# Attention prologue reordered: the first five value projections staged in banks VO and OT, with the PE, DVE, Pool and sync-queue start-up sequences rearranged around them

A Trainium2 kernel in raw Bass, reviewed for correctness before it was run.

## The reference

~~~python
import numpy as np
import jax
import jax.numpy as jnp
def _softmax(x, axis=-1):
    return jax.nn.softmax(x, axis=axis)
def _gelu(x):
    return jax.nn.gelu(x, approximate=True)
def _silu(x):
    return jax.nn.silu(x)
def _sigmoid(x):
    return jax.nn.sigmoid(x)
def _layernorm(x, axis=-1, eps=1e-05):
    m = jnp.mean(x, axis=axis, keepdims=True)
    v = jnp.var(x, axis=axis, keepdims=True)
    return (x - m) / jnp.sqrt(v + eps)
def _scatter_add(tgt, idx, src, axis=0):
    return tgt.at[idx].add(src)
def _segment_sum(src, seg, n):
    return jax.ops.segment_sum(src, seg, n)
kernel_name = 'mk_seq_postln_d1_jaxref_r4_80ed1f'
def setup_inputs(seed: int=0):
    np.random.seed(seed)
    _w = jnp.asarray
    def _L0_attn_setup():
        import jax, jax.numpy as jnp
        import numpy as np
        N_HEADS = 16
        WINDOW = 128
        EPS = 1e-06
        NEG_INF = -1e+30
        def _l2norm(t):
            n = jnp.sqrt(jnp.sum(t * t, axis=-1, keepdims=True))
            return t / jnp.maximum(n, EPS)
        key = jax.random.key(seed)
        ks = jax.random.split(key, 5)
        B, T, D = (2, 512, 256)
        scale = 1.0 / np.sqrt(D)
        return {'x': jax.random.normal(ks[0], (B, T, D), dtype=jnp.float32), 'Wq': jax.random.normal(ks[1], (D, D), dtype=jnp.float32) * scale, 'Wk': jax.random.normal(ks[2], (D, D), dtype=jnp.float32) * scale, 'Wv': jax.random.normal(ks[3], (D, D), dtype=jnp.float32) * scale, 'Wo': jax.random.normal(ks[4], (D, D), dtype=jnp.float32) * scale}
    _L0_attn_in = _L0_attn_setup()
    def _L0_ffn_setup():
        import jax, jax.numpy as jnp
        import numpy as np
        def _binarize(w):
            alpha = jax.lax.stop_gradient(jnp.mean(jnp.abs(w), axis=1, keepdims=True))
            bw = alpha * jnp.sign(w)
            return w + jax.lax.stop_gradient(bw - w)
        key = jax.random.key(seed)
        k1, k2, k3, k4, k5 = jax.random.split(key, 5)
        D, H = (256, 1024)
        x = jax.random.normal(k1, (64, 196, D), dtype=jnp.float32)
        w1 = jax.random.normal(k2, (H, D), dtype=jnp.float32) * 0.02
        b1 = jax.random.normal(k3, (H,), dtype=jnp.float32) * 0.02
        w2 = jax.random.normal(k4, (D, H), dtype=jnp.float32) * 0.02
        b2 = jax.random.normal(k5, (D,), dtype=jnp.float32) * 0.02
        return {'x': x, 'w1': w1, 'b1': b1, 'w2': w2, 'b2': b2}
    _L0_ffn_in = _L0_ffn_setup()
    _d = {'L0_attn_x': _L0_attn_in['x'], 'L0_attn_Wq': _L0_attn_in['Wq'], 'L0_attn_Wk': _L0_attn_in['Wk'], 'L0_attn_Wv': _L0_attn_in['Wv'], 'L0_attn_Wo': _L0_attn_in['Wo'], 'L0_ffn_w1': _L0_ffn_in['w1'], 'L0_ffn_b1': _L0_ffn_in['b1'], 'L0_ffn_w2': _L0_ffn_in['w2'], 'L0_ffn_b2': _L0_ffn_in['b2']}
    _x0 = _d['L0_attn_x']
    _d['L0_attn_x'] = jax.random.normal(jax.random.fold_in(jax.random.key(seed), 1), (1, 4096, 256), dtype=_x0.dtype)
    del _x0
    return _d
def reference(L0_attn_x, L0_attn_Wq, L0_attn_Wk, L0_attn_Wv, L0_attn_Wo, L0_ffn_w1, L0_ffn_b1, L0_ffn_w2, L0_ffn_b2):
    def _L0_attn_ref(x, Wq, Wk, Wv, Wo):
        import jax, jax.numpy as jnp
        import numpy as np
        N_HEADS = 16
        WINDOW = 128
        EPS = 1e-06
        NEG_INF = -1e+30
        def _l2norm(t):
            n = jnp.sqrt(jnp.sum(t * t, axis=-1, keepdims=True))
            return t / jnp.maximum(n, EPS)
        B, T, D = x.shape
        H, hd = (N_HEADS, D // N_HEADS)
        def proj(W):
            return jnp.einsum('btd,ed->bte', x, W).reshape(B, T, H, hd).transpose(0, 2, 1, 3)
        q = _l2norm(proj(Wq))
        k = _l2norm(proj(Wk))
        v = proj(Wv)
        attn = jnp.einsum('bhqd,bhkd->bhqk', q, k)
        pos = jnp.arange(T)
        rel = pos[None, :] - pos[:, None]
        mask = (rel < 0) | (rel >= WINDOW)
        base = jnp.linspace(0.0, 1.0, H, dtype=x.dtype)
        slopes = jnp.power(jnp.asarray(2.0, x.dtype), -(8.0 * base))
        alibi = -jnp.abs(rel).astype(x.dtype)[None, :, :] * slopes[:, None, None]
        bias = jnp.where(mask[None, :, :], jnp.asarray(NEG_INF, x.dtype), alibi)
        attn = jax.nn.softmax(attn + bias[None], axis=-1)
        out = jnp.einsum('bhqk,bhkd->bhqd', attn, v)
        out = out.transpose(0, 2, 1, 3).reshape(B, T, D)
        return jnp.einsum('btd,ed->bte', out, Wo)
    def _L0_ffn_ref(x, w1, b1, w2, b2):
        import jax, jax.numpy as jnp
        import numpy as np
        def _binarize(w):
            alpha = jax.lax.stop_gradient(jnp.mean(jnp.abs(w), axis=1, keepdims=True))
            bw = alpha * jnp.sign(w)
            return w + jax.lax.stop_gradient(bw - w)
        bw1 = _binarize(w1)
        h = jnp.einsum('bsd,hd->bsh', x, bw1) + b1
        h = jax.nn.gelu(h, approximate=False)
        bw2 = _binarize(w2)
        out = jnp.einsum('bsh,dh->bsd', h, bw2) + b2
        return out
    x = L0_attn_x
    x = _layernorm(x + _L0_attn_ref(x, L0_attn_Wq, L0_attn_Wk, L0_attn_Wv, L0_attn_Wo), axis=-1)
    x = _layernorm(x + _L0_ffn_ref(x, L0_ffn_w1, L0_ffn_b1, L0_ffn_w2, L0_ffn_b2), axis=-1)
    return x
_drawn_inputs = setup_inputs
def setup_inputs(seed=0):
    import zlib
    import numpy as np
    out = dict(_drawn_inputs(seed))
    spreads = {}
    factors = {'L0_ffn_b1': 8.0, 'L0_ffn_b2': 2.923}
    for name, (base, spread) in spreads.items():
        noise = np.random.default_rng([zlib.crc32(name.encode()), seed]).standard_normal(out[name].shape)
        drawn = base * np.exp(spread * noise) if base else spread * noise
        out[name] = jnp.asarray(drawn.astype(out[name].dtype))
    for name, factor in factors.items():
        out[name] = (out[name] * factor).astype(out[name].dtype)
    return out
~~~

## The kernel before

This version passed the check below.

Parts that the change does not touch are left out, as marked.

~~~python
import math
from contextlib import ExitStack
import numpy as np
import concourse.bass as bass
from concourse import mybir
F32 = mybir.dt.float32
F16 = mybir.dt.float16
I32 = mybir.dt.int32
ALU = mybir.AluOpType
ACT = mybir.ActivationFunctionType
AX = mybir.AxisListType
P = 128
D = 256
DC = D // P
T = 4096
NB = T // P
H = 16
HD = D // H
XS = 4
CH = 4
NC = H // CH
HID = 1024
HC = HID // P
GB = 4
NG = NB // GB
LATE = 7
Y_SCALE = 2.0 ** 11
NORM_EPS = 1e-6
LN_EPS = 1e-5
QK_SCALE = 2.0 ** 10
FADE_ZERO = 72
SLOPES = [2.0 ** (-8.0 * h / (H - 1)) for h in range(H)]
NORM_OPS = 6
WARM = 8
HEAD = 3
OWN_AT, NEAR_AT = (2, 3, 4, 5), (0, 1)
def head_of(c, hp, t):
    return CH * c + 2 * t + hp
SLOTS = [head_of(c, hp, t) for c in range(NC) for hp in range(2) for t in range(2)]
WO_SLOTS = [SLOTS[CH * (2 * half + k) + m] for k in range(DC) for m in range(CH) for half in range(2)]
def slope_parts(h):
    slope = float(np.float32(SLOPES[h]))
    unit = 2.0 ** (math.floor(math.log2(slope)) - 14)
    high = math.floor(slope / unit) * unit
    return high, slope - high
HIDDEN_BANKS = (2, 3, 4, 5, 6, 2, 3, 4, 7, 5, 6, 2, 3, 4, 7, 5)
FIRST_BANKS = (0, 2, 3, 4, 5, 6, 2, 3)
FIRST_BY_ACT = tuple(range(HC))
def hidden_bank(n, k, par):
    return FIRST_BANKS[k] if isinstance(n, int) and n == 0 else HIDDEN_BANKS[par * HC + k]
def high_count(n, k):
    if isinstance(n, int) and n == 0:
        return FIRST_BY_ACT.index(k) + 1
    return len(FIRST_BY_ACT) + n * HC - HC + k + 1
def bank_age(at):
    before = HIDDEN_BANKS + HIDDEN_BANKS[:at]
    return next(n for n in range(1, len(before) + 1) if before[-n] == HIDDEN_BANKS[at])
def count(sem_engine, sem, value):
    if isinstance(value, int) and value <= 0:
        return
    sem_engine.wait_ge(sem, value)
def norm_base(i, next3):
    return (i + 3) * NORM_OPS if next3 else NB * NORM_OPS + (i - NB + 3) * (NORM_OPS - 1) - 1
def norm_columns(next3, ln):
    return slice(0 if next3 else 2 * H, 2 * H + 1 if ln else 2 * H)
def build(nc, x, xT, wqkvT, woT, w1, w1T, b1c, w2T, b2, out):
    with ExitStack() as ctx:
        def sb(name, shape, dt=F32):
            return ctx.enter_context(nc.sbuf_tensor(name, shape, dt))
        def sem(name):
            return ctx.enter_context(nc.semaphore(name))
# ... lines 72 to 119 left out
               for at in (w12[:], prob[:, NEAR_AT[0]:NEAR_AT[1] + 1].rearrange("p s h q -> p s (h q)"))]
        bound = sb("bound", [P, HC])
        abs_bias = sb("abs_bias", [P, HC])
        bound1 = sb("bound1", [P, 1])
        bound_max = sb("bound_max", [1, 1])
        h_scale = sb("h_scale", [P, 1])
        h_unscale = sb("h_unscale", [P, 1])
        z = sb("z", [P, GB, D])
        resid_group = resid[:].rearrange("p (g b) d -> p g b d", b=GB)
        zstats = sb("zstats", [P, 6])
        last_stats = sb("last_stats", [P, 2, 6])
        zmv = sb("zmv", [P, 2, GB, 2])
        zrstd = sb("zrstd", [P, 2, GB])
        shift = sb("shift", [P, 2 * GB])
        fifth_shift = sb("fifth_shift", [P, 2])
        eps = sb("eps", [P, 1])
        ps = ctx.enter_context(nc.psum_tensor("ps", [P, 8, 512], F32))
        QK, VO, SC, OT = (0, 2), 1, 3, 7
        first_values = (ps[:, VO, 0:D], ps[:, OT, 0:D], ps[:, OT, D:2 * D])
        rden_in_psum = ps[:, VO, D + 192:D + 192 + H]
        late_rden = ps[:, VO, 0:H]
        parts_in_psum = tuple(ps[:, VO, D + 64 * n:D + 64 * n + 2 * H + 1] for n in range(3))
        def in_psum(i, next3):
            return next3 and (not isinstance(i, int) or i > -HEAD)
        def root_parts(i, next3):
            return parts_in_psum if in_psum(i, next3) else (half[:], nt_a[:], nt_b[:])
        ZBANKS, LAST_ZBANKS = (0, 1, 0, 1), (0, 1, 2, 3)
        LAST_HALVES = 3, 4
        turned_at, bound_at, mean_at = ps[0:1, VO, D:D + P], ps[:, VO, D + P:D + P + 1], ps[:, VO, 0:D]
        x_in = [sem(f"x_in_{n}") for n in range(XS)]
        wqk_in = [sem(f"wqk_in_{k}") for k in range(DC)]
        wv_in, wo_in = sem("wv_in"), sem("wo_in")
        first_resid = [sem("first_resid_pair"), sem("second_resid_pair")]
        w2_in, w1t_in, bias_in = sem("w2_in"), sem("w1t_in"), sem("bias_in")
        w1_in = sem("w1_in")
        consts = sem("consts")
        id_zero, idx_made, layout = sem("id_zero"), sem("idx_made"), sem("layout")
        id_made = sem("id_made")
        fade_made = sem("fade_made")
        qkproj_done, sq_done, ss_done, newton, qkn_done = (
            sem(n) for n in ("qkproj_done", "sq_done", "ss_done", "newton", "qkn_done"))
        first_high, first_low = sem("first_high"), sem("first_low")
        hi_done, lo_done, parts_ready = sem("hi_done"), sem("lo_done"), sem("parts_ready")
        qk_in = [sem("qk_in_even"), sem("qk_in_odd")]
        v_done, v_ready = sem("v_done"), sem("v_ready")
        s_done, exp_done, cut_ready = sem("s_done"), sem("exp_done"), sem("cut_ready")
        pv_done, sums_turned = sem("pv_done"), sem("sums_turned")
# ... lines 167 to 189 left out
        def _(sp):
            def load_block(n, slot):
                count(sp, v_done, n - XS + 1)
                sp.dma_start(xt[:, slot], xT[n]).then_inc(x_in[slot], 16)
                sp.dma_start(resid[:, n, :], x[n]).then_inc(x_in[slot], 16)
            def turn_parts(n, s):
                scored, doubled = (n - 2) * NC, n + 1
                if not isinstance(n, int):
                    scored, doubled = sp.to_reg(scored), sp.to_reg(doubled)
                sp.wait_ge(wv_in, 16)
                count(sp, s_done, scored)
                if isinstance(n, int) and n < HEAD:
                    sp.wait_ge(first_low, n + 1)
                sp.wait_ge(parts_ready, doubled)
                sp.dma_start_transpose(qkT[:, :, s, :],
                                       parts[:, s % 2].rearrange("p h a d -> p (h a d)")).then_inc(qk_in[s % 2], 16)
            sp.dma_start(wqkv[:, 0, 0:2 * D], wqkvT[:, 0, 0:2 * D]).then_inc(wqk_in[0], 16)
            for n in range(1, XS):
                sp.dma_start(xt[:, n], xT[n]).then_inc(x_in[n], 16)
            sp.dma_start(wqkv[:, :, 2 * D:3 * D], wqkvT[:, :, 2 * D:3 * D]).then_inc(wv_in, 16)
            sp.dma_start(w2_t, w2T).then_inc(w2_in, 16)
            for n in range(HEAD):
                load_block(XS + n, n)
                turn_parts(n, n)
            sp.dma_start(wo[:], woT).then_inc(wo_in, 16)
            turn_parts(3, 3)
            for n in range(2):
                sp.dma_start(resid[:, n, :], x[n]).then_inc(first_resid[0], 16)
            turn_parts(XS, 0)
            load_block(XS + 3, 3)
            for n in range(2, XS):
                sp.dma_start(resid[:, n, :], x[n]).then_inc(first_resid[1], 16)
            load_block(2 * XS, 0)
            for s in range(1, XS):
                turn_parts(XS + s, s)
                load_block(2 * XS + s, s)
            with sp.Fori(0, NB // XS - 5) as t:
                for s in range(XS):
                    turn_parts(t * XS + 2 * XS + s, s)
                    load_block(t * XS + 3 * XS + s, s)
            for dst, src in ((bias1, b1c), (bias2, b2)):
                sp.dma_start(dst[:], src).then_inc(bias_in, 16)
            for s in range(XS):
                cols = slice(s * HID // XS, s * HID // XS + HID // XS)
                turn_parts(NB - 3 * XS + s, s)
                load_block(NB - 2 * XS + s, s)
                sp.dma_start(w1_t[:, :, cols], w1T[:, :, cols]).then_inc(w1t_in, 16)
            for s in range(XS):
                rows = slice(s * HC // XS, s * HC // XS + HC // XS)
                turn_parts(NB - 2 * XS + s, s)
                load_block(NB - XS + s, s)
                sp.dma_start(w1_nat[:, rows, :], w1[:, rows, :]).then_inc(w1_in, 16)
            def turn_y(n, par):
                low, used = n * GB + GB, n * HC - HC
                if not isinstance(n, int):
                    low, used = sp.to_reg(low), sp.to_reg(used)
                sp.wait_ge(wv_in, 16)
# ... lines 247 to 277 left out
        def _(pe):
            def scores(i, c, par, slot, both):
                turned, taken = 8 * (i - par) + 16, i * NC + c - 1
                if not isinstance(i, int):
# ... lines 282 to 289 left out
                for t in range(2):
                    for hp in range(2):
                        row = slice(64 * hp, 64 * hp + 64)
                        queries = qkT[row, 2 * c + t]
                        for half, (first, last) in enumerate(windows):
# ... lines 295 to 300 left out
                            mm = nc.tensor.matmul(ps[keys, SC + 2 * (c % 2) + hp, 2 * P * t + first:2 * P * t + last],
                                                  qkT[row, H // 2 + 2 * c + t, slot, keys], moving,
                                                  start=True, stop=True)
                mm.then_inc(s_done, 1)
            def weighted_sum(q, c, slot, near=True, added_at=0):
                if c == 0:
                    pe.wait_ge(v_ready, q + 2 if near else NB)
                    count(pe, sums_turned, q)
                if c == added_at:
                    count(pe, resid_done, q - 1 if not isinstance(q, int) or q < NB - 2 else 0)
                if c % 2 == 0:
                    if near:
                        pe.wait_ge(cut_ready, (q + 1) * (NC // 2) + c // 2 + 1)
                    else:
                        pe.wait_ge(own_cut, c // 2 + 1)
                for n in range(2 if near else 1):
                    for m in range(CH):
                        if n == 0:
                            v, p = faded[:, 0, slot, CH * c + m, :], prob[:, OWN_AT[slot], CH * c + m, :]
                        else:
                            v, p = faded[:, 1, (slot + 1) % XS, CH * c + m, :], prob[:, NEAR_AT[(slot + 1) % 2], CH * c + m, :]
                        mm = nc.tensor.matmul(ps[32 * m:32 * m + HD + 1, OT, P * c:P * c + P], v, p,
                                              start=(n == 0), stop=(n == 1 or not near))
                if c == NC - 1:
                    mm.then_inc(pv_done, 1)
            def project_qk(n, slot):
                pe.wait_ge(x_in[slot], (n - slot) * (32 // XS) + 16)
                count(pe, qkn_done, n - 1)
                for k in range(DC):
                    mm = nc.tensor.matmul(ps[:, QK[slot % 2], :], xt[:, slot, k, :], wqkv[:, k, 0:2 * D],
                                          start=(k == 0), stop=(k == DC - 1))
                mm.then_inc(qkproj_done, 1)
            def first_value(n):
                pe.wait_ge(x_in[n], 16)
                for k in range(DC):
                    mm = nc.tensor.matmul(first_values[n], xt[:, n, k, :], wqkv[:, k, 2 * D:3 * D],
                                          start=(k == 0), stop=(k == DC - 1))
                mm.then_inc(v_done, 1)
            def project_v(n, slot, ahead=0):
                count(pe, v_ready, n)
                if not isinstance(n, int) or n < NB - 1:
                    pe.wait_ge(newton, norm_base(n - 2 + ahead, True) + NORM_OPS)
                count(pe, onorm_done, n - 3)
                for k in range(DC):
                    mm = nc.tensor.matmul(ps[:, VO, 0:D], xt[:, slot, k, :], wqkv[:, k, 2 * D:3 * D],
                                          start=(k == 0), stop=(k == DC - 1))
                mm.then_inc(v_done, 1)
            def project_out(q, par):
                pe.wait_ge(ot_ready, q + 1)
                pe.wait_ge(sums_turned, q + 2)
                for k in range(DC):
                    mm = nc.tensor.matmul(ps[:, OT, D * par:D * par + D], oT[:, par, k, :], wo[:, k, :],
                                          start=(k == 0), stop=(k == DC - 1))
                mm.then_inc(wo_done, 1)
            def project_late(q):
                pe.wait_ge(ot_ready, q + 1)
                pe.wait_ge(v_ready, NB)
                count(pe, resid_done, q if q > NB - 4 else 0)
                for k in range(DC):
                    mm = nc.tensor.matmul(ps[:, VO, D:2 * D], oT[:, q % 2, k, :], wo[:, k, :],
                                          start=(k == 0), stop=(k == DC - 1))
                mm.then_inc(wo_done, 1)
            def step(i, slot, out=True, pv=True, next1=True, next3=True, both=True, early=False,
                     amid=None, before_values=None, behind=None):
                par = slot % 2
                scores(i, 0, par, slot, both)
                scores(i, 1, par, slot, both)
                if amid:
                    amid()
# ... lines 370 to 383 left out
                if pv:
                    for c in range(NC):
                        weighted_sum(i - 2, c, (slot - 2) % XS)
            def keep_warm(times, bank):
                for n in range(times):
                    nc.tensor.matmul(ps[:, bank, 0:P], mean_ones[:], mean_ones[:], start=True, stop=True)
            pe.wait_ge(layout, 1)
            keep_warm(WARM, QK[1])
            for k in range(DC):
                pe.wait_ge(wqk_in[k], 16)
                pe.wait_ge(x_in[0], 16)
                mm = nc.tensor.matmul(ps[:, QK[0], :], xt[:, 0, k, :], wqkv[:, k, 0:2 * D], start=(k == 0), stop=(k == DC - 1))
            mm.then_inc(qkproj_done, 1)
            project_qk(1, 1)
            pe.wait_ge(wv_in, 16)
            first_value(0)
            project_qk(2, 2)
            pe.wait_ge(consts, 1)
            first_value(1)
            project_qk(3, 3)
            first_value(2)
            pe.wait_ge(consts, 2)
            for i in range(2):
                for c in (0, 1):
                    scores(i, c, i, i, i > 0)
                project_qk(i + 4, i)
                for c in (2, 3):
                    scores(i, c, i, i, i > 0)
            for c in (0, 1):
                scores(2, c, 0, 2, True)
            project_qk(6, 2)
            for c in (2, 3):
                scores(2, c, 0, 2, True)
            project_v(3, 3, ahead=1)
            for c in range(NC):
                weighted_sum(0, c, 0)
            for c in (0, 1):
                scores(3, c, 1, 3, True)
            project_v(4, 0, ahead=1)
            for c in (2, 3):
                scores(3, c, 1, 3, True)
            for c in range(NC):
                weighted_sum(1, c, 1)
            pe.wait_ge(wo_in, 16)
            with pe.Fori(0, (NB - 12) // XS) as t:
                for n in range(XS):
                    step(t * XS + 4 + n, n)
            def turn_bound():
                pe.wait_ge(bound_done, 1)
                pe.wait_ge(v_ready, NB)
                pe.wait_ge(onorm_done, NB - 3)
                nc.tensor.transpose(turned_at, bound1[:], id32[:]).then_inc(bound_turned, 1)
            def spread_bound():
                pe.wait_ge(bound_max_done, 1)
                nc.tensor.matmul(bound_at, mean_ones[0:1, :], bound_max[:], start=True, stop=True).then_inc(bound_all, 1)
            def hidden(n, k, par):
                bank = hidden_bank(n, k, par)
                if isinstance(n, int) and n == 0:
                    pe.wait_ge(sgn_ready, 3 + k // 2)
                    if k < 2:
                        pe.wait_ge(qkn_done, NB - 1 + k)
                    elif k < 6:
                        pe.wait_ge(exp_done, NB * NC - (k < 4))
                    else:
                        pe.wait_ge(hlo_done, FIRST_BANKS.index(bank) + 1)
                elif isinstance(n, int) and n == 1:
                    used = FIRST_BANKS + HIDDEN_BANKS[HC:HC + k]
                    if bank in used:
                        pe.wait_ge(hlo_done, max(at for at, b in enumerate(used) if b == bank) + 1)
                    else:
                        pe.wait_ge(sums_turned, NB)
                else:
                    pe.wait_ge(hlo_done, n * HC + k - bank_age(par * HC + k) + 1)
                if k == 0:
                    pe.wait_ge(y_in[par], (n - par) * 8 + 16)
                for m, (a, c) in enumerate((a, c) for a in range(2) for c in range(DC)):
                    mm = nc.tensor.matmul(ps[:, bank, :], sgn1[:, c, P * k:P * k + P], yT[:, par, a, c, :, :],
                                          start=(m == 0), stop=(m == 2 * DC - 1))
                mm.then_inc(h_done, 1)
            def means():
                pe.wait_ge(w2_summed, 4)
                pe.wait_ge(abs_done, 6)
                nc.tensor.matmul(mean_at, mean_ones[:], w2_sum[:], start=True, stop=True).then_inc(means_done, 1)
            def second(g, b, par, banks=ZBANKS):
                if b < 2 or banks is ZBANKS:
# ... lines 469 to 475 left out
                for m, (a, k) in enumerate((a, k) for a in range(2) for k in range(HC)):
# ... lines 477 to 480 left out
                    mm = nc.tensor.matmul(ps[:, banks[b], 0:D], hid[par][:, a, k, P * b:P * b + P], sgn2[:, k, :],
                                          start=(m == 0), stop=(m == 2 * HC - 1))
                mm.then_inc(ffn2_done, 1)
            def group_step(g, par):
                for b in range(GB):
# ... lines 486 to 545 left out
            for n in range(2):
                for m, (a, k) in enumerate((a, k) for a in range(2) for k in range(HC)):
                    mm = nc.tensor.matmul(ps[:, LAST_HALVES[n], 0:P], hid[1][:, a, k, P * (GB - 1):P * GB],
                                          sgn2[:, k, P * n:P * n + P], start=(m == 0), stop=(m == 2 * HC - 1))
                mm.then_inc(ffn2_done, 1)
        @block.scalar
        def _(act):
            def squares(n, par):
                act.wait_ge(qkproj_done, n + 1)
                count(act, ss_done, n)
                nc.scalar.activation(sq[:], ps[:, QK[par], :], ACT.Square, scale=1.0 / QK_SCALE).then_inc(sq_done, 1)
            def root(half_, ln_, y, done, base, seeded):
                act.wait_ge(done, base + seeded)
                nc.scalar.activation(ln_, half_, ACT.Ln, scale=-2.0).then_inc(done, 1)
                act.wait_ge(done, base + seeded + 1)
                nc.scalar.activation(y, ln_, ACT.Exp, scale=-0.5).then_inc(done, 1)
            def high_halves(n, par, first=False):
                act.wait_ge(qkn_done, n + 1)
                count(act, qk_in[par], 8 * (n - 2 - par) + 16 if not isinstance(n, int) or n >= 2 else 0)
# ... lines 565 to 578 left out
            def exps(i, c, slot, both=True):
                own, near = OWN_AT[slot], NEAR_AT[slot % 2]
                at = slice(near, own + 1, own - near)
                act.wait_ge(s_done, i * NC + c + 1)
                if c == 0:
                    count(act, pv_done, i - 2)
# ... lines 585 to 591 left out
                nc.scalar.activation(to, scored, ACT.Exp, scale=QK_SCALE ** -2).then_inc(exp_done, 1)
            def step(i, slot, next2=True, next3=True, ln=True, before_rows=None, amid=None, tail=None):
                par = slot % 2
                exps(i, 0, slot)
# ... lines 596 to 621 left out
            def signs1(quarter):
                cols = slice(quarter * HID // GB, quarter * HID // GB + HID // GB)
                act.wait_ge(w1t_in, 16 * XS)
                nc.scalar.activation(sgn1[:, :, cols], w1_t[:, :, cols], ACT.Sign).then_inc(sgn_ready, 1)
            act.dma_start(xt[:, 0], xT[0]).then_inc(x_in[0], 16)
            act.dma_start(wqkv[:, 1, 0:2 * D], wqkvT[:, 1, 0:2 * D]).then_inc(wqk_in[1], 16)
            nc.scalar.preload_act_table_set("natural_log_exp_and_others")
            act.wait_ge(layout, 4)
# ... lines 630 to 727 left out
        def _(dve):
# ... lines 729 to 738 left out
            def turn_sums(q):
                dve.wait_ge(pv_done, q + 1)
                count(dve, onorm_done, q)
                nc.vector.transpose(turned[:].rearrange("p b d -> p (b d)"), ps[:, OT, :]).then_inc(sums_turned, 1)
            def scale_sums(q, par):
                to = late_rden if isinstance(q, int) and q >= NB - 3 else rden_in_psum
                dve.wait_ge(sums_turned, q + 1)
                nc.vector.reciprocal(to, turned[:, :, HD]).then_inc(rden_done, 1)
                dve.wait_ge(rden_done, q + 1)
# ... lines 748 to 760 left out
            def add_output(q, par=0, late=False):
                if isinstance(q, int) and q == 0:
                    dve.wait_ge(first_resid[0], 16 * 2)
                dve.wait_ge(wo_done, q + 1)
                added = ps[:, VO, D:2 * D] if late else ps[:, OT, D * par:D * par + D]
                nc.vector.tensor_tensor(resid[:, q, :], resid[:, q, :], added, ALU.add).then_inc(resid_done, 1)
            def row_stats(n, to):
                dve.wait_ge(consts, 2)
                dve.wait_ge(resid_done, n + 1)
                count(dve, aggr_done, n)
                nc.vector.bn_stats(stats[:], resid[:, n, :]).then_inc(stats_done, 1)
                dve.wait_ge(consts, 2)
                dve.wait_ge(stats_done, n + 1)
                count(dve, y_done, n if to is mv else 0)
                nc.vector.bn_aggr(to[:], stats[:]).then_inc(aggr_done, 1)
            def double(n, par):
                dve.wait_ge(lo_done, n + 1)
                nc.vector.tensor_copy(parts[:, par, 0:H, 2:4, :],
                                      parts[:, par, 0:H, 0:2, :]).then_inc(parts_ready, 1)
            def split_keys(n):
                dve.wait_ge(hi_done, n + 1)
                par = n % 2
                nc.vector.tensor_tensor(parts[:, par, H:2 * H, 2:4, :],
                                        qkn[:, par, D:2 * D].rearrange("p (h d) -> p h d", d=HD).unsqueeze(2).to_broadcast(
                                            [P, H, 2, HD]),
                                        parts[:, par, H:2 * H, 0:2, :], ALU.subtract).then_inc(first_low, 1)
                double(n, par)
            def fade_values(n, slot):
                first = isinstance(n, int) and n < HEAD
                dve.wait_ge(v_done, HEAD if first else n + 1)
                count(dve, pv_done, n - 3)
                v = (first_values[n] if first else ps[:, VO, 0:D]).rearrange("p (h d) -> p h d", d=HD)
                nc.vector.tensor_tensor(faded[:, :, slot, :, 0:HD], v.unsqueeze(1).to_broadcast([P, 2, H, HD]),
                                        fade[:].unsqueeze(3).to_broadcast([P, 2, H, HD]), ALU.mult).then_inc(v_ready, 1)
            def sums_of(n):
                base = norm_base(n - 3, True)
                dve.wait_ge(sq_done, n + 1)
                count(dve, newton, base - NORM_OPS + 1)
                nc.vector.tensor_reduce(ss[:], sq[:].rearrange("p (h d) -> p h d", d=HD), AX.X, ALU.add).then_inc(ss_done, 1)
            def seeds_of(n, ln):
                to = root_parts(n - 3, True)[0]
                if ln:
                    dve.wait_ge(aggr_done, n - 6)
                    rsqrt_seed(mv[:, 1:2], to[:, 2 * H:2 * H + 1], LN_EPS, ALU.add, ln_seed, Y_SCALE)
                dve.wait_ge(ss_done, n + 1)
                count(dve, qkn_done, n)
                if ln:
                    dve.wait_ge(ln_seed, n - 6)
                rsqrt_seed(ss[:], to[:, 0:2 * H], (NORM_EPS / QK_SCALE) ** 2, ALU.max, newton)
            def round_of(i, next3, ln):
                cols = norm_columns(next3, ln)
                rsqrt_round(*(part[:, cols] for part in root_parts(i, next3)), rnorm[:, cols], newton, norm_base(i, next3))
            def normalise_rows(n, par):
                dve.wait_ge(newton, norm_base(n - 3, True) + NORM_OPS)
                count(dve, lo_done, n - 1)
                nc.vector.tensor_tensor(qkn[:, par, :].rearrange("p (h d) -> p h d", d=HD),
                                        ps[:, QK[par], :].rearrange("p (h d) -> p h d", d=HD),
                                        rnorm[:, 0:2 * H].unsqueeze(2).to_broadcast([P, 2 * H, HD]),
                                        ALU.mult).then_inc(qkn_done, 1)
            def y_row(n, next3):
                dve.wait_ge(consts, 2)
                dve.wait_ge(newton, norm_base(n + 4, next3) + NORM_OPS)
                nc.vector.tensor_scalar(resid[:, n, :], resid[:, n, :], mv[:, 0:1],
                                        rnorm[:, 2 * H:2 * H + 1], ALU.subtract, ALU.mult).then_inc(y_done, 1)
# ... lines 825 to 851 left out
            made.then_inc(layout, 1)
            nc.vector.memset(ps[:, OT, :], 0.0).then_inc(consts, 1)
            nc.vector.memset(ps[:, SC:SC + 4, :], 0.0)
            dve.wait_ge(idx_made, 1)
# ... lines 856 to 870 left out
            made.then_inc(consts, 1)
            def abs_w2(first, last):
                cols = slice(first, last)
                dve.wait_ge(w2_in, 16)
                nc.vector.tensor_reduce(w2_sum[:, cols], w2_t[:, :, cols].rearrange("p k d -> p d k"), AX.X, ALU.add,
                                        apply_absolute_value=True).then_inc(w2_summed, 1)
            def abs_w1(first, last):
                rows = slice(first, last)
                dve.wait_ge(w1_in, 16 * XS)
                nc.vector.tensor_reduce(alpha1[:, rows], w1_nat[:, rows, :], AX.X, ALU.add,
                                        apply_absolute_value=True).then_inc(abs_done, 1)
            def take_bound():
                dve.wait_ge(bound_turned, 1)
                nc.vector.tensor_reduce(bound_max[:], turned_at, AX.X, ALU.max).then_inc(bound_max_done, 1)
            sums_of(0)
            seeds_of(0, False)
            round_of(-3, True, False)
            normalise_rows(0, 0)
            sums_of(1)
            dve.wait_ge(v_done, 1)
            seeds_of(1, False)
            split_keys(0)
# ... lines 893 to 895 left out
            sums_of(2)
            seeds_of(2, False)
            split_keys(1)
            round_of(-1, True, False)
            normalise_rows(2, 0)
            dve.wait_ge(first_low, 2)
            sums_of(3)
            seeds_of(3, False)
            split_keys(2)
            round_of(0, True, False)
            normalise_rows(3, 1)
            dve.wait_ge(first_low, 3)
            fade_values(0, 0)
            sums_of(4)
            seeds_of(4, False)
            fade_values(1, 1)
            round_of(1, True, False)
            normalise_rows(4, 0)
            double(3, 1)
            fade_values(2, 2)
            sums_of(5)
            seeds_of(5, False)
            abs_w2(0, P // 2)
            round_of(2, True, False)
            normalise_rows(5, 1)
            double(4, 0)
            sums_of(6)
            abs_w2(P // 2, P)
            fade_values(3, 3)
            seeds_of(6, False)
            turn_sums(0)
            round_of(3, True, False)
            normalise_rows(6, 0)
            scale_sums(0, 0)
            double(5, 1)
            fade_values(4, 0)
            abs_w2(P, P + P // 2)
            step(4, 0, prev_ln=False, prev3=False)
            dve.wait_ge(first_resid[1], 16 * 2)
            with dve.Fori(0, (NB - 12) // XS) as t:
                for n in range(XS):
                    step(t * XS + 5 + n, (n + 1) % XS)
            def size_of_bias():
                dve.wait_ge(bias_in, 16 * 2)
                nc.vector.scalar_tensor_tensor(out=abs_bias[:], in0=bias1[:], scalar=-1.0, in1=bias1[:], op0=ALU.mult,
                                               op1=ALU.max).then_inc(abs_done, 1)
            def bound_rows():
                dve.wait_ge(abs_done, 3)
                nc.vector.tensor_tensor(bound[:], abs_bias[:], alpha1[:], ALU.add).then_inc(abs_done, 1)
                dve.wait_ge(abs_done, 4)
                nc.vector.tensor_reduce(bound1[:], bound[:], AX.X, ALU.max).then_inc(bound_done, 1)
                nc.vector.tensor_scalar(alpha1[:], alpha1[:], 1.0 / (D * Y_SCALE), None, ALU.mult).then_inc(abs_done, 1)
            def scale_bound():
                dve.wait_ge(bound_all, 1)
                nc.vector.tensor_scalar(bound1[:], bound_at, 1e-30 / HID, HID * 2.0 ** -14, ALU.max, ALU.mult).then_inc(abs_done, 1)
            def hidden_scales():
                dve.wait_ge(abs_done, 6)
# ... lines 953 to 968 left out
            turn_sums(NB - 6)
            dve.wait_ge(newton, norm_base(NB - 4, True) + 3)
            scale_sums(NB - 6, 0)
            round_of(NB - 4, True, True)
# ... lines 973 to 1001 left out
            def scale_out(g, b, banks=ZBANKS):
                m = g * GB + b
                dve.wait_ge(ffn2_done, m + 1)
                if not isinstance(g, int) or g > 0:
                    dve.wait_ge(zsum, m - GB + 1)
                nc.vector.tensor_tensor(z[:, b, :], ps[:, banks[b], 0:D], alpha2[:], ALU.mult).then_inc(zscaled, 1)
            def statistics(g, b, par, stat=None):
                m = g * GB + b
# ... lines 1010 to 1132 left out
        def _(pool):
# ... lines 1134 to 1150 left out
            def cut_pair(i, pair, slot, both=True):
                own = cut_tile(i, pair, slot, 0)
                if both:
                    cut_tile(i, pair, slot, 1).then_inc(cut_ready, 1)
                else:
                    own.then_inc(cut_ready, 1)
            def low_halves(n, par):
                split = pool.to_reg(n + 1)
                pool.wait_ge(id_zero, 2)
                pool.wait_ge(hi_done, split)
                src = qkn[:, par, :].rearrange("p (h d) -> p h d", d=HD)
                nc.gpsimd.tensor_tensor(parts[:, par, 0:H, 1, :], src[:, 0:H, :], parts[:, par, 0:H, 0, :],
                                        ALU.subtract)
                nc.gpsimd.tensor_tensor(parts[:, par, H:2 * H, 2:4, :],
                                        src[:, H:2 * H, :].unsqueeze(2).to_broadcast([P, H, 2, HD]),
                                        parts[:, par, H:2 * H, 0:2, :], ALU.subtract).then_inc(lo_done, 1)
            def step(i, slot, next2=True, both=True, low_at=1, ahead=0, behind=None):
                for pair in range(NC // 2):
                    if next2 and pair == low_at:
                        low_halves(i + 2 + ahead, (slot + ahead) % 2)
                    cut_pair(i, pair, slot, both)
                if behind:
                    behind()
            for n in range(HEAD):
                pool.wait_ge(first_high, n + 1)
                nc.gpsimd.tensor_tensor(parts[:, n % 2, 0:H, 1, :], qkn[:, n % 2, 0:D].rearrange("p (h d) -> p h d", d=HD),
                                        parts[:, n % 2, 0:H, 0, :], ALU.subtract).then_inc(lo_done, 1)
            step(0, 0, both=False, ahead=1)
            step(1, 1, ahead=1)
            step(2, 2, ahead=1)
            step(3, 3, next2=False)
            step(4, 0, low_at=0)
            with pool.Fori(0, (NB - 12) // XS) as t:
                for n in range(XS):
                    step(t * XS + 5 + n, (n + 1) % XS, low_at=0)
            def low_y(n, b, par):
                m = n * GB + b
                blocks = m + 1
                pool.wait_ge(id_zero, 2)
                pool.wait_ge(yhi_done, blocks)
                nc.gpsimd.tensor_tensor(yparts[:, par, 1, :, b, :], resid4[:, m, :, :], yparts[:, par, 0, :, b, :],
                                        ALU.subtract).then_inc(ylo_done, 1)
            def add_b2(n, b):
                m = n * GB + b
                blocks = m + 1
                pool.wait_ge(id_zero, 2)
                pool.wait_ge(ylo_done, blocks)
                nc.gpsimd.tensor_tensor(resid[:, m, :], resid[:, m, :], bias2[:], ALU.add).then_inc(yb_done, 1)
# ... lines 1199 to 1266 left out
_OUT = "out_dram"
def kernel(L0_attn_x, L0_attn_Wq, L0_attn_Wk, L0_attn_Wv, L0_attn_Wo, L0_ffn_w1, L0_ffn_b1, L0_ffn_w2, L0_ffn_b2):
# ... lines 1269 to 1288 left out
    args = [nc.dram_tensor(f"in_{n}", a.shape, F32, kind="ExternalInput").ap() for n, a in arrays.items()]
    out = nc.dram_tensor(_OUT, (T, D), F32, kind="ExternalOutput").ap()
# ... lines 1291 to 1294 left out
~~~

## The change

The change extends the early value path from three blocks to five. Values 3 and 4 now land in the halves of bank OT instead of bank VO, so they no longer wait for the reciprocal-root scratch that shares VO. With that dependency gone, query/key projections 5 and 6 are issued earlier on the PE, and block 7 is loaded earlier. The DVE takes seeds, sums and fades in an order meant to leave fewer bubbles before the steady loop, and Pool defers one low-half split.

~~~diff
--- before.py
+++ after.py
@@ -32,8 +32,9 @@
 SLOPES = [2.0 ** (-8.0 * h / (H - 1)) for h in range(H)]
 NORM_OPS = 6
 WARM = 8
 HEAD = 3
+EARLY = 5
 OWN_AT, NEAR_AT = (2, 3, 4, 5), (0, 1)
 def head_of(c, hp, t):
     return CH * c + 2 * t + hp
 SLOTS = [head_of(c, hp, t) for c in range(NC) for hp in range(2) for t in range(2)]
@@ -134,9 +135,9 @@
         fifth_shift = sb("fifth_shift", [P, 2])
         eps = sb("eps", [P, 1])
         ps = ctx.enter_context(nc.psum_tensor("ps", [P, 8, 512], F32))
         QK, VO, SC, OT = (0, 2), 1, 3, 7
-        first_values = (ps[:, VO, 0:D], ps[:, OT, 0:D], ps[:, OT, D:2 * D])
+        first_values = (ps[:, VO, 0:D],) + tuple(ps[:, OT, D * half:D * half + D] for half in (0, 1, 0, 1))
         rden_in_psum = ps[:, VO, D + 192:D + 192 + H]
         late_rden = ps[:, VO, 0:H]
         parts_in_psum = tuple(ps[:, VO, D + 64 * n:D + 64 * n + 2 * H + 1] for n in range(3))
         def in_psum(i, next3):
@@ -212,12 +213,12 @@
                 load_block(XS + n, n)
                 turn_parts(n, n)
             sp.dma_start(wo[:], woT).then_inc(wo_in, 16)
             turn_parts(3, 3)
+            load_block(XS + 3, 3)
             for n in range(2):
                 sp.dma_start(resid[:, n, :], x[n]).then_inc(first_resid[0], 16)
             turn_parts(XS, 0)
-            load_block(XS + 3, 3)
             for n in range(2, XS):
                 sp.dma_start(resid[:, n, :], x[n]).then_inc(first_resid[1], 16)
             load_block(2 * XS, 0)
             for s in range(1, XS):
@@ -330,17 +331,18 @@
                     mm = nc.tensor.matmul(ps[:, QK[slot % 2], :], xt[:, slot, k, :], wqkv[:, k, 0:2 * D],
                                           start=(k == 0), stop=(k == DC - 1))
                 mm.then_inc(qkproj_done, 1)
             def first_value(n):
-                pe.wait_ge(x_in[n], 16)
+                count(pe, v_ready, n if n >= HEAD else 0)
+                pe.wait_ge(x_in[n % XS], (n - n % XS) * (32 // XS) + 16)
                 for k in range(DC):
-                    mm = nc.tensor.matmul(first_values[n], xt[:, n, k, :], wqkv[:, k, 2 * D:3 * D],
+                    mm = nc.tensor.matmul(first_values[n], xt[:, n % XS, k, :], wqkv[:, k, 2 * D:3 * D],
                                           start=(k == 0), stop=(k == DC - 1))
                 mm.then_inc(v_done, 1)
-            def project_v(n, slot, ahead=0):
+            def project_v(n, slot):
                 count(pe, v_ready, n)
                 if not isinstance(n, int) or n < NB - 1:
-                    pe.wait_ge(newton, norm_base(n - 2 + ahead, True) + NORM_OPS)
+                    pe.wait_ge(newton, norm_base(n - 2, True) + NORM_OPS)
                 count(pe, onorm_done, n - 3)
                 for k in range(DC):
                     mm = nc.tensor.matmul(ps[:, VO, 0:D], xt[:, slot, k, :], wqkv[:, k, 2 * D:3 * D],
                                           start=(k == 0), stop=(k == DC - 1))
@@ -405,24 +407,26 @@
             pe.wait_ge(consts, 2)
             for i in range(2):
                 for c in (0, 1):
                     scores(i, c, i, i, i > 0)
-                project_qk(i + 4, i)
+                if i == 0:
+                    project_qk(4, 0)
                 for c in (2, 3):
                     scores(i, c, i, i, i > 0)
-            for c in (0, 1):
+                project_qk(i + 5, i + 1)
+            first_value(3)
+            for c in range(NC):
                 scores(2, c, 0, 2, True)
-            project_qk(6, 2)
-            for c in (2, 3):
-                scores(2, c, 0, 2, True)
-            project_v(3, 3, ahead=1)
+            pe.wait_ge(v_ready, 4)
             for c in range(NC):
                 weighted_sum(0, c, 0)
             for c in (0, 1):
                 scores(3, c, 1, 3, True)
-            project_v(4, 0, ahead=1)
+            pe.wait_ge(sums_turned, 1)
+            first_value(4)
             for c in (2, 3):
                 scores(3, c, 1, 3, True)
+            pe.wait_ge(v_ready, 5)
             for c in range(NC):
                 weighted_sum(1, c, 1)
             pe.wait_ge(wo_in, 16)
             with pe.Fori(0, (NB - 12) // XS) as t:
@@ -785,10 +789,10 @@
                                             [P, H, 2, HD]),
                                         parts[:, par, H:2 * H, 0:2, :], ALU.subtract).then_inc(first_low, 1)
                 double(n, par)
             def fade_values(n, slot):
-                first = isinstance(n, int) and n < HEAD
-                dve.wait_ge(v_done, HEAD if first else n + 1)
+                first = isinstance(n, int) and n < EARLY
+                dve.wait_ge(v_done, max(HEAD, n + 1) if first else n + 1)
                 count(dve, pv_done, n - 3)
                 v = (first_values[n] if first else ps[:, VO, 0:D]).rearrange("p (h d) -> p h d", d=HD)
                 nc.vector.tensor_tensor(faded[:, :, slot, :, 0:HD], v.unsqueeze(1).to_broadcast([P, 2, H, HD]),
                                         fade[:].unsqueeze(3).to_broadcast([P, 2, H, HD]), ALU.mult).then_inc(v_ready, 1)
@@ -915,21 +919,21 @@
             fade_values(2, 2)
             sums_of(5)
             seeds_of(5, False)
             abs_w2(0, P // 2)
+            fade_values(3, 3)
             round_of(2, True, False)
             normalise_rows(5, 1)
             double(4, 0)
             sums_of(6)
+            seeds_of(6, False)
             abs_w2(P // 2, P)
-            fade_values(3, 3)
-            seeds_of(6, False)
             turn_sums(0)
+            scale_sums(0, 0)
             round_of(3, True, False)
             normalise_rows(6, 0)
-            scale_sums(0, 0)
+            fade_values(4, 0)
             double(5, 1)
-            fade_values(4, 0)
             abs_w2(P, P + P // 2)
             step(4, 0, prev_ln=False, prev3=False)
             dve.wait_ge(first_resid[1], 16 * 2)
             with dve.Fori(0, (NB - 12) // XS) as t:
@@ -1168,17 +1172,19 @@
                 for pair in range(NC // 2):
                     if next2 and pair == low_at:
                         low_halves(i + 2 + ahead, (slot + ahead) % 2)
                     cut_pair(i, pair, slot, both)
+                if next2 and low_at == NC // 2:
+                    low_halves(i + 2 + ahead, (slot + ahead) % 2)
                 if behind:
                     behind()
             for n in range(HEAD):
                 pool.wait_ge(first_high, n + 1)
                 nc.gpsimd.tensor_tensor(parts[:, n % 2, 0:H, 1, :], qkn[:, n % 2, 0:D].rearrange("p (h d) -> p h d", d=HD),
                                         parts[:, n % 2, 0:H, 0, :], ALU.subtract).then_inc(lo_done, 1)
             step(0, 0, both=False, ahead=1)
             step(1, 1, ahead=1)
-            step(2, 2, ahead=1)
+            step(2, 2, low_at=2, ahead=1)
             step(3, 3, next2=False)
             step(4, 0, low_at=0)
             with pool.Fori(0, (NB - 12) // XS) as t:
                 for n in range(XS):
~~~

## The check

The check is the build for the chip, then a run in the instruction-level simulator with its race detector on. The run must end, and the outputs must be finite and agree with the reference within bounds. The ways it can end:

A. it passes
B. a data race: two accesses to the same memory (SBUF, PSUM or DRAM) that nothing orders, a PSUM bank conflict among them
C. a semaphore race: a wait that different increments can meet, or an increment or clear that is not ordered with a wait and can change what the wait sees
D. deadlock or hang: instructions wait on each other for ever, whether the build finds the cycle, the simulator stops, or the run times out
E. NaN or inf turns up in an output or on the way
F. wrong values: finite, but they differ from the reference by more than the check allows
G. a read of memory that was never written or still holds another tile's data, or an access out of bounds
H. the build refuses the kernel: no space, an operand or instruction that the hardware rules do not allow, or a check of the builder such as low-precision accumulation
I. the chip stops the program with an error

## The review, before the run

**PSUM bank VO, DVE against ACT (least trust).** VO holds more than values. `parts_in_psum` places the three root scratch tiles at D, D+64 and D+128. `rden_in_psum` sits at D+192 of the same bank, on the same 128 partitions. For block 6, `root_parts(3, True)` selects the PSUM tiles because `in_psum(3, True)` holds. `seeds_of(6)` writes the half there, and ACT's `root` then runs Ln and Exp on those tiles.

The old DVE order was `turn_sums(0)`, `round_of(3)`, `normalise_rows(6)`, `scale_sums(0, 0)`. By then `normalise_rows(6)` had waited for the whole newton sequence, so ACT had left the bank. The new order is `seeds_of(6)`, `abs_w2`, `turn_sums(0)`, `scale_sums(0, 0)`, `round_of(3, True, False)`.

`scale_sums` waits only on `sums_turned` and then issues `nc.vector.reciprocal(to, ...)` into VO. Nothing there waits for ACT's root of block 6. The tail of the kernel uses the same order but inserts `dve.wait_ge(newton, norm_base(NB - 4, True) + 3)` between `turn_sums` and `scale_sums`. That +3 counts the seed, Ln and Exp. The prologue has no counterpart, which would be `norm_base(3, True) + 3 = 39`.

An indirect order was sought.
- `turn_sums(0)` waits for `pv_done` 1, so `weighted_sum(0)` must follow `scores(2, 3)`.
- `scores(2, 3)` needs `exp_done >= 10`, which means `exps(2, 1)` has finished.
- `weighted_sum(0)` also needs `v_ready` 4 and `cut_ready` 4. Neither reaches root(3).
- ACT's program is unchanged. In the old version `seeds_of(6)` followed `fade_values(3, 3)`, which needed `project_v(3)`, issued behind `scores(2, 3)`. Root(3) therefore had to stand after `exps(2, 1)` on ACT, or the passing version would have deadlocked.

So `exp_done >= 10` does not cover root(3), and the other direction is not ordered either. The addresses are disjoint. The Trainium skill's PSUM page nevertheless says that VectorE and ScalarE touching one bank and quadrant together is a collision even on disjoint columns.

**OT bank.** `first_value(3)` waits `v_ready >= 3`, so the fades of values 1 and 2 have finished reading. `weighted_sum(0)` follows `pe.wait_ge(v_ready, 4)`. `first_value(4)` follows `sums_turned` 1, and `weighted_sum(1)` follows `v_ready` 5. All safe. Stale rows in the transpose are finite and unused.

**fade_values.** The waits are `v_done` 4 and 5 for n = 3 and 4, which match PE issue order. The slot 0 rewrite for n = 4 waits `pv_done >= 1`. Safe.

**VO against PE.** The next `project_v(5)` waits `newton` through norm_base(3)+6, `v_ready` 5 and `onorm_done` 2. Safe.

**xt slots.** `first_value(4)` waits `x_in[0] >= 48`, which is 16 + 32. `first_value(3)` waits `x_in[3] >= 16`. `load_block(7, 3)` waits `v_done` 4 and `load_block(8, 0)` waits 5. Safe.

**Deadlock.**
- `load_block(7, 3)` now blocks the sync queue until `first_value(3)`. That needs `project_qk(6)` (`qkn_done` 5, `x_in[2]` 48) and fades 0 to 2, which use transposes up to block 1. None needs `turn_parts(4)`.
- `fade_values(3)` precedes `normalise_rows(5)`, but `project_qk(6)` needs only `normalise_rows(4)`.
- `fade_values(4)` precedes `double(5, 1)`, and `first_value(4)` does not need block 5's transpose.
- The hidden ACT prologue leaves a little doubt over `project_qk(5)` and `project_qk(6)` moving ahead of scores 1 and 2.

**Pool.** With `low_at=2`, the loop over pairs 0 and 1 skips the split and the added branch runs `low_halves(5, 1)` once. `lo_done` still reaches 6, and `normalise_rows(6)` needs only 5. Safe.

**QK banks.** `project_qk(n)` still waits `qkn_done >= n-1`. Safe.

**Numerics and build.** Arithmetic, dtypes and shapes are the same, and each matmul output stays within one bank.

Chances: A 17%, B 70%, C 2%, D 7%, E 1%, F 1%, G 1%, H 0.5%, I 0.5%.

Forecast: B

## The result

The version failed with a data race.

~~~text
PsumBankConflict: PSUM bank conflict (core 0): DVE WRITE(ps) and the earlier Activation READ(ps) both use PSUM bank 1, partitions 0-31, and nothing orders them: the earlier instruction is Activation instruction #49 and engine DVE is only synchronized with Activation instructions through #44. Two engines may not access one 2048-byte PSUM bank within the same 32-partition quadrant at the same time, reads included and whether or not their bytes overlap (here partitions 0-127 on Activation and 0-127 on DVE): the bank is one single-ported RAM per partition and the hardware does not arbitrate. On trn2 the NEFF runs to completion and NRT reports TRAINIUM_NC_ERROR_TYPE_PSUM_COLLISION (NRT_EXEC_COMPLETED_WITH_ERR, code 1004), a colliding read can return corrupted data and a colliding Activation or DVE write is mostly dropped; measured for every pairing of a PE write, an Activation read or write and a DVE read or write in one block, clean across quadrants and across banks. Order the two with a semaphore wait, or put them on different banks. (neuron-cc's scheduler fences such pairs, in a pass concourse does not run; Tile serializes the accesses to each PSUM bank.)
Prior Instruction I-2943 : ACT Activation wait:S[newton]>=37 out=[dt.float32@lnx_set:[[33, 128], [1, 32]]] in=[dt.float32@ps_set+768:[[4096, 128], [1, 32]], 0, -2, 0] func=ActivationFunctionType.Ln  update:S[newton]++1
Current Instruction I-3879 : DVE Reciprocal wait:S[sums_turned]>=1 out=[dt.float32@ps_set+960:[[4096, 128], [1, 16]]] in=[dt.float32@turned_set+16:[[512, 128], [32, 16]]]  update:S[rden_done]++1
~~~

## The repair

A later version passed the same check. Against the failing version:

~~~diff
--- before.py
+++ after.py
@@ -922,18 +922,19 @@
             abs_w2(0, P // 2)
             fade_values(3, 3)
             round_of(2, True, False)
             normalise_rows(5, 1)
             double(4, 0)
             sums_of(6)
             seeds_of(6, False)
             abs_w2(P // 2, P)
             turn_sums(0)
+            dve.wait_ge(newton, norm_base(3, True) + 3)
             scale_sums(0, 0)
             round_of(3, True, False)
             normalise_rows(6, 0)
             fade_values(4, 0)
             double(5, 1)
             abs_w2(P, P + P // 2)
             step(4, 0, prev_ln=False, prev3=False)
             dve.wait_ge(first_resid[1], 16 * 2)
             with dve.Fori(0, (NB - 12) // XS) as t:
~~~

## Why

**The fault.** The change moves `scale_sums(0, 0)` in the DVE prologue from behind `normalise_rows(6, 0)` to just behind `turn_sums(0)`. There nothing holds it back until ACT has left bank 1.

**What the two instructions touch.** The ACT instruction reads `ps_set+768`. That is 512 + 256, so bank 1 (`VO`) at column D, which is `parts_in_psum[0]`. The DVE instruction writes `ps_set+960`, which is 512 + 256 + 192: bank 1 at column D + 192, which is `rden_in_psum`. The bytes are disjoint. Bank and partitions are the same, and the checker objects to that.

**Which root it is.** `norm_base(3, True)` is (3 + 3) * 6 = 36. `seeds_of(6, False)` writes block 6's half into VO and brings `newton` to 37. In `root`, the Ln waits `base + seeded`, that is 37, as the message prints. The Ln brings the count to 38 and the Exp to 39.

**The missing edge.** After `seeds_of(6, False)` the DVE runs `abs_w2(P // 2, P)`, `turn_sums(0)` and `scale_sums(0, 0)`. The reciprocal's own wait is `sums_turned` >= 1, which the DVE's own transpose raises.
- `turn_sums(0)` waits `pv_done` 1. On the PE, `weighted_sum(0)` stands behind `scores(2, 3)`, whose `taken` is 2 * 4 + 3 - 1 = 10.
- The wait that uses `taken` is in left-out lines. Read as a wait on `exp_done`, it orders the DVE behind ACT's first ten `exps`, but not behind the root of block 6. The message bears out the second part: the DVE is synchronized with ACT through #44, and the Ln is #49.

**Why the earlier version passed.** There `normalise_rows(6, 0)` came before `scale_sums(0, 0)`. It waits `newton` >= 36 + 6 = 42, which comes after the Ln and the Exp.

**The repair.** It adds one line, `dve.wait_ge(newton, norm_base(3, True) + 3)`, between `turn_sums(0)` and `scale_sums(0, 0)`. The value is 39: seed, Ln and Exp.
- Since 39 needs the Exp, and the Exp waits for the Ln's increment, the Ln's read is complete before the reciprocal writes.
- The seed stands earlier in DVE order, so 39 can be reached without `scale_sums`, and the passing run confirms it ends.
- ACT's next root, for block 7, must wait for a later DVE seed, so the opposite order is closed too.

This is a true cure, a real order on the real hazard. The tail already has the same wait, `norm_base(NB - 4, True) + 3`, in the same place.

**What has nothing to do with it.** The repaired version keeps the rest of the change: values 3 and 4 in OT, the earlier projections 5 and 6, the moved `load_block(XS + 3, 3)`, the other DVE moves and the Pool reordering. It passes with all of them.

**Not settled.** The message shows the Ln writing `lnx`, not PSUM. The arguments of ACT's `root` calls are in left-out lines. A wait for 38 might therefore satisfy the checker; not run. Putting `scale_sums(0, 0)` back behind `normalise_rows(6, 0)` should also restore the order; not run. How near the two come in time on a chip is not shown.

## On a chip

Yes, if the two overlap in time: the Trainium skill's PSUM page reports that ScalarE and VectorE accesses to one bank and quadrant raise the collision error (status 1004) even at disjoint columns, and that a colliding read mostly gets wrong data. Here that read is the Ln's input for block 6's norms, while a write that collides only with a read was measured to land intact. No chip run of this kernel is shown.

## The review in hindsight

The forecast was right and named the instruction pair. The deciding step was to place `scale_sums(0, 0)` against the root of block 6 in bank VO and to see that it "waits only on `sums_turned`". Comparing the prologue with the tail then gave the missing wait, 39, which is the line the repair adds. Tracing `pv_done` back through `scores(2, 3)` to `exp_done` 10 closed an indirect path that might have supplied the order, and the tool's gap between #44 and #49 agrees that the Ln is not covered.

One sentence was too broad: "ACT's `root` then runs Ln and Exp on those tiles." `root` takes `half_`, `ln_` and `y` separately. The tool shows the Ln reading the half in PSUM and writing `lnx`, and the Exp reads `ln_`, so its input is not in the bank. The verdict does not rest on that, since the Ln's read alone makes the conflict.

## What to carry to other kernels

When an instruction is moved ahead of another on one engine, list the waits it used to inherit from the instruction it passed, and check which of them it still needs. In PSUM, ask this per bank and quadrant rather than per address: small scratch tiles packed into one bank tie together engines that share no data. If another part of the kernel uses the same new order, compare the waits there line by line, because a wait present in one copy and absent in the other is a strong lead.
